# A change to a kernel

A Trainium2 kernel in Tile for eight cores. Each change is traced through the code before it is run; then its result is given, and at the end why.

## The inputs

From the reference program:

~~~python
kernel_name = 'mk_seq_postln_d1_jaxref_r4_a01e9a'
~~~

The reference program's inputs, by name, type and shape, before any split over the cores:

~~~text
L0_attn_x: bfloat16 [4, 2048, 256]
L0_attn_wq1: bfloat16 [128, 128]
L0_attn_bq1: bfloat16 [128]
L0_attn_wk1: bfloat16 [128, 128]
L0_attn_bk1: bfloat16 [128]
L0_attn_wv1: bfloat16 [128, 128]
L0_attn_bv1: bfloat16 [128]
L0_attn_wo1: bfloat16 [128, 128]
L0_attn_bo1: bfloat16 [128]
L0_attn_wq2: bfloat16 [128, 128]
L0_attn_bq2: bfloat16 [128]
L0_attn_wk2: bfloat16 [128, 128]
L0_attn_bk2: bfloat16 [128]
L0_attn_wv2: bfloat16 [128, 128]
L0_attn_bv2: bfloat16 [128]
L0_attn_wo2: bfloat16 [128, 128]
L0_attn_bo2: bfloat16 [128]
L0_attn_g1: bfloat16 [128]
L0_attn_be1: bfloat16 [128]
L0_attn_g2: bfloat16 [128]
L0_attn_be2: bfloat16 [128]
L0_attn_w_ff1: bfloat16 [1024, 256]
L0_attn_b_ff1: bfloat16 [1024]
L0_attn_w_ff2: bfloat16 [256, 1024]
L0_attn_b_ff2: bfloat16 [256]
L0_attn_g_ff: bfloat16 [256]
L0_attn_be_ff: bfloat16 [256]
L0_ffn_gate_w: bfloat16 [16, 256]
L0_ffn_gate_bias: bfloat16 [16]
L0_ffn_Wg: bfloat16 [16, 128, 256]
L0_ffn_Wu: bfloat16 [16, 128, 256]
L0_ffn_Wd: bfloat16 [16, 256, 128]
L0_ffn_Ws_g: bfloat16 [256, 256]
L0_ffn_Ws_u: bfloat16 [256, 256]
L0_ffn_Ws_d: bfloat16 [256, 256]
~~~

## The kernel

This version passes the check below.

~~~python
import numpy as np
import concourse.bass as bass
import concourse.tile as tile
from concourse import mybir
F32 = mybir.dt.float32
BF = mybir.dt.bfloat16
HF = mybir.dt.float16
ACT = mybir.ActivationFunctionType
ALU = mybir.AluOpType
PSUM = bass.MemoryType.PSUM
DRAM = bass.MemoryType.DRAM
NB = 16
NQ = 1024
QB = 256
NH = 8
VW = 17
SHIFT = -30.0
DEN_LOW, DEN_HIGH = 1e-26, 1e30
KONE = 64.0
EPS = 1e-5
def input_shard_spec():
    eight = ("core_a", "core_b", "hbm")
    return {
        "L0_attn_x": (("core_a", "core_b"), None, None),
        "L0_attn_w_ff1": (eight, None),
        "L0_attn_w_ff2": (None, eight),
        "L0_ffn_Wg": (eight, None, None),
        "L0_ffn_Wu": (eight, None, None),
        "L0_ffn_Wd": (eight, None, None),
    }
def _constants():
    A = np.array([[0.9, 0.9], [-0.01, 0.99]], dtype=np.float64)
    b = np.array([0.1, 0.01])
    pw = [np.eye(2)]
    for _ in range(2100):
        pw.append(A @ pw[-1])
    T = np.zeros((128, 128))
    for s in range(128):
        for t in range(s, 128):
            T[s, t] = (pw[t - s] @ b)[0]
    T0 = T.copy()
    for t in range(128):
        T0[0, t] = pw[t][0, 0]
    e = np.stack([pw[127 - s] @ b for s in range(128)])
    e0 = e.copy()
    e0[0] = pw[127][:, 0]
    EZ = np.zeros((128, 256))
    EZ[:, 126:128] = e
    half_mats, half_g = [], []
    for h in range(2):
        E_0 = np.zeros((128, 128))
        E_8 = np.zeros((128, 128))
        E_0[:, 0:2] = e0 if h == 0 else e
        E_8[:, 16:18] = e0 if h == 1 else e
        half_mats.append(np.concatenate([T0 if h == 0 else T, T0 if h == 1 else T, E_0, E_8], axis=1))
        G = np.zeros((32, NB, 128))
        for j in range(NB):
            for i in range(NB):
                ti, tj = (i + 8 * h) % NB, (j + 8 * h) % NB
                if ti < tj:
                    for t in range(128):
                        G[2 * i : 2 * i + 2, j, t] = pw[128 * (tj - 1 - ti) + t + 1][0, :]
        half_g.append(G.reshape(32, NB * 128))
    sel = np.zeros((128, 256))
    for h in range(NH):
        for d in range(16):
            sel[h * 16 + d, (h // 4) * 128 + (h % 4) * 32 + d] = 1.0
    one = np.zeros((128, 4))
    for p in range(128):
        if p % 32 in (16, 17):
            one[p, 1::2] = KONE
    small = np.concatenate([np.eye(128), sel, one, np.ones((128, 4))], axis=1).astype(np.float16)
    holt = np.concatenate([T, EZ], axis=1).astype(np.float16)
    return small, holt, np.concatenate(half_mats).astype(np.float16), np.concatenate(half_g).astype(np.float16)
def kernel(tc, ins, outs):
    nc = tc.nc
    W = {k.replace("L0_attn_", "").replace("L0_ffn_", ""): v for k, v in ins.items()}
    out = outs[0]
    small_np, holt_np, hv_np, gc_np = _constants()
    small_d = nc.inline_tensor(small_np, name="c_small")
    holt_d = nc.inline_tensor(holt_np, name="c_holt")
    hv_d = nc.inline_tensor(hv_np, name="c_hv")
    gc_d = nc.inline_tensor(gc_np, name="c_gc")
    SYNC = mybir.DependencyInfo(mybir.DependencyClass.Sync, mybir.DependencyReason.DATA)
    NOSYNC = mybir.DependencyInfo(mybir.DependencyClass.NoSync, mybir.DependencyReason.DATA)
    from contextlib import ExitStack
    with ExitStack() as es:
        cp = es.enter_context(tc.tile_pool(name="const", bufs=1))
        wk = es.enter_context(tc.tile_pool(name="work", bufs=2))
        pp = es.enter_context(tc.tile_pool(name="probs", bufs=8))
        ps = es.enter_context(tc.tile_pool(name="ps", bufs=1, space=PSUM))
        dp = es.enter_context(tc.tile_pool(name="dram", bufs=2, space=DRAM))
        def s_tile(dtype=F32):
            n = 1024 if dtype == F32 else 2048
            return ps.tile([128, n], dtype, tag="S", bufs=3, name="S")
        tail = [0]
        def f_tile(dtype=F32):
            n = 512 if dtype == F32 else 1024
            if tail[0]:
                tail[0] += 1
                if tail[0] % 2:
                    return ps.tile([128, n], dtype, tag="A", bufs=1, name="A")
            return ps.tile([128, n], dtype, tag="F", bufs=1, name="F")
        x = W["x"]
        warm = cp.tile([128, 1], F32, name="warm")
        nc.vector.memset(warm[:], 0.0)
        nc.scalar.activation(out=warm[:], in_=warm[:], func=ACT.Exp)
        pid = nc.sync.partition_id()
        own = pid % 2
        off = own * NQ
        off2 = ((pid + 1) % 2) * NQ
        small = cp.tile([128, 392], HF, name="small")
        nc.scalar.dma_start(out=small[:], in_=small_d[:, :])
        ident = small[:, 0:128]
        sel = small[:, 128:384]
        kone = small[:, 384:388]
        ones = small[:, 388:389]
        x_nat = cp.tile([128, NB, 256], BF, name="x_nat")
        for c in range(4):
            o_ = (off if c < 2 else off2) + (c % 2) * 512
            nc.sync.dma_start(out=x_nat[:, 4 * c : 4 * c + 4, :],
                              in_=x[0, bass.ds(o_, 512), :].rearrange("(b p) d -> p b d", p=128))
        wn = {}
        bcol = {}
        for m in (1, 2):
            wn[m] = cp.tile([128, 4, 128], BF, name=f"wn{m}")
            bcol[m] = cp.tile([128, 2], BF, name=f"bcol{m}")
        def load_w(m):
            for i, nm in enumerate(("wq", "wk", "wv")):
                nc.scalar.dma_start(out=wn[m][:, i, :], in_=W[f"{nm}{m}"][:, :])
                if i < 2:
                    nc.scalar.dma_start(out=bcol[m][:, i : i + 1],
                                        in_=W[("bq", "bk")[i] + str(m)][:].rearrange("(p o) -> p o", o=1))
        load_w(1)
        bc = {}
        def bcast_row(nm, n):
            t = bc[nm] = cp.tile([128, n], BF, name=f"bc_{nm}")
            nc.gpsimd.dma_start(out=t[:], in_=W[nm][:].partition_broadcast(128))
        VPF = {}
        VP = {}
        for m in (1, 2):
            VPF[m] = cp.tile([128, NB * NH * VW + 16], HF, name=f"VP{m}")
            VP[m] = VPF[m][:, 0 : NB * NH * VW].rearrange("p (b h v) -> p b h v", b=NB, h=NH)
        bcast_row("bv1", 128)
        nc.gpsimd.memset(VP[1][:, :, :, 16:17], 1.0)
        nc.gpsimd.memset(VPF[1][:, NB * NH * VW :], 0.0)
        holt = cp.tile([128, 384], HF, name="holt")
        nc.sync.dma_start(out=holt[:], in_=holt_d[:, :])
        hv = cp.tile([128, 512], HF, name="hv")
        nc.sync.dma_start(out=hv[:], in_=hv_d[bass.ds(own * 128, 128), :])
        gc = cp.tile([32, NB * 128], HF, name="gc", tag="shC")
        nc.sync.dma_start(out=gc[:], in_=gc_d[bass.ds(own * 32, 32), :])
        for i, nm in enumerate(("wq", "wk", "wv")):
            nc.sync.dma_start(out=wn[2][:, i, :], in_=W[f"{nm}2"][:, :])
        for i, nm in enumerate(("bq2", "bk2")):
            nc.sync.dma_start(out=bcol[2][:, i : i + 1], in_=W[nm][:].rearrange("(p o) -> p o", o=1))
        for m in (1, 2):
            nc.sync.dma_start(out=wn[m][:, 3, :], in_=W[f"wo{m}"][:, :])
        nc.gpsimd.memset(VP[2][:, :, :, 16:17], 1.0)
        nc.gpsimd.memset(VPF[2][:, NB * NH * VW :], 0.0)
        for nm in ("bv2", "bo1", "bo2", "g1", "be1", "g2", "be2"):
            bcast_row(nm, 128)
        for nm in ("b_ff2", "g_ff", "be_ff"):
            bcast_row(nm, 256)
        bcast_row("gate_bias", 16)
        b1c = cp.tile([128, 8], BF, name="b1c")
        nc.sync.dma_start(out=b1c[:], in_=W["b_ff1"][:].rearrange("(i p) -> p i", p=128))
        wnat = cp.tile([128, 16, 128], BF, name="wnat", tag="every")
        nc.sync.dma_start(out=wnat[:, 0:4, :].rearrange("p (e k) h -> p e (k h)", e=2),
                          in_=W["Wg"][:, :, :].rearrange("e i h -> i e h"))
        nc.sync.dma_start(out=wnat[:, 4:8, :].rearrange("p (e k) h -> p e (k h)", e=2),
                          in_=W["Wu"][:, :, :].rearrange("e i h -> i e h"))
        for e in range(2):
            nc.sync.dma_start(out=wnat[:, 8 + 2 * e : 10 + 2 * e, :],
                              in_=W["Wd"][e, :, :].rearrange("(hh p) i -> p hh i", p=128))
        nc.sync.dma_start(out=wnat[:, 12:14, :].rearrange("p k h -> p (k h)"), in_=W["w_ff1"][:, :])
        nc.sync.dma_start(out=wnat[:, 14:16, :], in_=W["w_ff2"][:, :].rearrange("(hh p) i -> p hh i", p=128))
        wsn = cp.tile([128, 3, 2, 256], BF, name="wsn")
        for i, nm in enumerate(("Ws_g", "Ws_u", "Ws_d")):
            nc.sync.dma_start(out=wsn[:, i, :, :], in_=W[nm][:, :].rearrange("(a p) h -> p a h", p=128))
        gwn = cp.tile([16, 256], BF, name="gwn")
        nc.sync.dma_start(out=gwn[:], in_=W["gate_w"][:, :])
        identb = cp.tile([128, 128], BF, name="identb")
        nc.vector.tensor_copy(out=identb[:], in_=ident)
        mhalf = cp.tile([128, 4], F32, name="mhalf")
        nc.gpsimd.memset(mhalf[:], -0.5)
        KT = {}
        QT = {}
        woP = {}
        wT = {}
        bpad = {}
        for m in (1, 2):
            for g in (0, 1):
                KT[m, g] = cp.tile([128, 2048], HF, name=f"KT{m}{g}")
                QT[m, g] = cp.tile([128, NQ], HF, name=f"QT{m}{g}")
            wT[m] = cp.tile([128, 640], BF, name=f"wT{m}")
            bpad[m] = cp.tile([128, 4], F32, name=f"bpad{m}")
        xT = cp.tile([128, 2048], BF, name="xT", tag="shA")
        xsT = cp.tile([128, 2048], HF, name="xsT", tag="shB")
        eng_rr = [0]
        def evac(out_, in_, eng=None):
            if eng is None:
                eng = "v"
            if eng == "v":
                nc.vector.tensor_copy(out=out_, in_=in_)
            else:
                nc.scalar.copy(out=out_, in_=in_)
        def evac_bias(out_, in_, bias, eng):
            if eng == "v":
                nc.vector.tensor_scalar(out=out_, in0=in_, scalar1=bias, scalar2=None, op0=ALU.add)
            else:
                nc.scalar.activation(out=out_, in_=in_, func=ACT.Identity, bias=bias)
        mm = nc.tensor.matmul
        def prep_weights(m, big):
            t = s_tile() if big else None
            parts = [(0, sel, 0, 256), (1, sel, 256, 512), (2, ident, 512, 640)]
            if big:
                for i, r, a, b_ in parts:
                    mm(t[:, a:b_], lhsT=wn[m][:, i, :], rhs=r, start=True, stop=True, skip_group_check=True)
                evac(wT[m][:], t[:, 0:640], "v")
                for g in range(2):
                    mm(t[:, 1016 + 2 * g : 1018 + 2 * g], lhsT=sel[:, g * 128 : (g + 1) * 128], rhs=bcol[m][:],
                       start=True, stop=True, skip_group_check=True)
                nc.vector.tensor_tensor(out=bpad[m][:], in0=t[:, 1016:1020], in1=kone, op=ALU.add)
            else:
                t = f_tile()
                for i, r, a, b_ in parts[:2]:
                    mm(t[:, a:b_], lhsT=wn[m][:, i, :], rhs=r, start=True, stop=True, skip_group_check=True)
                evac(wT[m][:, 0:512], t[:, 0:512])
                t = f_tile()
                for i, r, a, b_ in parts[2:]:
                    mm(t[:, a - 512 : b_ - 512], lhsT=wn[m][:, i, :], rhs=r, start=True, stop=True, skip_group_check=True)
                for g in range(2):
                    mm(t[:, 256 + 2 * g : 258 + 2 * g], lhsT=sel[:, g * 128 : (g + 1) * 128], rhs=bcol[m][:],
                       start=True, stop=True, skip_group_check=True)
                evac(wT[m][:, 512:640], t[:, 0:128])
                nc.vector.tensor_tensor(out=bpad[m][:], in0=t[:, 256:260], in1=kone, op=ALU.add)
        def prep_out(m):
            wop = cp.tile([128, 8, 32], BF, name=f"wop{m}")
            nc.gpsimd.memset(wop[:], 0.0)
            nc.gpsimd.tensor_copy(out=wop[:, :, 0:16], in_=wn[m][:, 3, :].rearrange("p (h d) -> p h d", d=16))
            woP[m] = cp.tile([128, 2, 128], BF, name=f"woP{m}")
            t = f_tile()
            for g in range(2):
                mm(t[:, g * 128 : (g + 1) * 128], lhsT=wop[:, 4 * g : 4 * g + 4, :].rearrange("p h d -> p (h d)"),
                   rhs=ident, start=True, stop=True, skip_group_check=True)
            evac(woP[m][:].rearrange("p g o -> p (g o)"), t[:, 0:256])
        def proj_qk(m, src, dst, wofs, bofs, g, c0, ncols, eng, big):
            t = s_tile() if big else f_tile()
            for c in range(0, ncols, 512):
                mm(t[:, c : c + 512], lhsT=wT[m][:, wofs + g * 128 : wofs + (g + 1) * 128],
                   rhs=src[:, c0 + c : c0 + c + 512], start=True, stop=True)
            evac_bias(dst[:, c0 : c0 + ncols], t[:, 0:ncols], bpad[m][:, 2 * g + bofs : 2 * g + bofs + 1], eng)
        def proj_v(m, src, b0, nblk, big):
            t = s_tile() if big else f_tile()
            for i in range(nblk):
                mm(t[:, i * 128 : (i + 1) * 128], lhsT=src[:, (b0 + i) * 128 : (b0 + i + 1) * 128],
                   rhs=wT[m][:, 512:640], start=True, stop=True, skip_group_check=True)
            nc.vector.tensor_tensor(
                out=VP[m][:, b0 : b0 + nblk, :, 0:16],
                in0=t[:, 0 : nblk * 128].rearrange("p (b h d) -> p b h d", h=NH, d=16),
                in1=bc[f"bv{m}"][:].rearrange("p (o h d) -> p o h d", o=1, h=NH).to_broadcast([128, nblk, NH, 16]),
                op=ALU.add,
            )
        prep_weights(1, True)
        xtiles = []
        for c in range(2):
            t = s_tile()
            for hf in range(2):
                for i in range(4):
                    mm(t[:, hf * 512 + i * 128 : hf * 512 + (i + 1) * 128], lhsT=x_nat[:, c * 8 + hf * 4 + i, 0:128],
                       rhs=ident, start=True, stop=True, skip_group_check=True)
                c0 = c * 1024 + hf * 512
                evac(xT[:, c0 : c0 + 512], t[:, hf * 512 : (hf + 1) * 512], "s" if hf == 0 else "v")
            if c == 0:
                for g in range(2):
                    proj_qk(1, xT, QT[1, g], 0, 0, g, 0, 1024, "s", True)
                    proj_qk(1, xT, KT[1, g], 256, 1, g, 0, 1024, "v", True)
        for g in range(2):
            proj_qk(1, xT, KT[1, g], 256, 1, g, 1024, 1024, "s", True)
        proj_v(1, xT, 0, 8, True)
        proj_v(1, xT, 8, 8, True)
        res = {}
        for m in (1, 2):
            res[m] = cp.tile([128, 8, 128], F32, name=f"res{m}")
        nc.gpsimd.tensor_tensor(
            out=res[1][:], in0=x_nat[:, 0:8, 0:128],
            in1=bc["bo1"][:].rearrange("p (o d) -> p o d", o=1).to_broadcast([128, 8, 128]), op=ALU.add,
        )
        last_exp = [None, None]
        shift = [SHIFT]
        dens = cp.tile([128, 8, 16], F32, name="dens")
        phases = [(k, m) for k in range(4) for m in (1, 2)]
        units = [(ph, g, kp) for ph in range(8) for kp in range(NB // 2) for g in range(2)]
        pend = {}
        def scores(u):
            if u >= len(units):
                return
            ph, g, kp = units[u]
            k, m = phases[ph]
            with tc.high_priority():
                tiles = [s_tile(), s_tile()]
                for kk in range(2):
                    blk = kp * 2 + kk
                    for j in range(4):
                        half, hh = divmod(j, 2)
                        last = mm(
                            tiles[half][:, hh * 512 + kk * 256 : hh * 512 + (kk + 1) * 256],
                            lhsT=KT[m, g][32 * j : 32 * j + 32, blk * 128 : (blk + 1) * 128],
                            rhs=QT[m, g][32 * j : 32 * j + 32, k * QB : (k + 1) * QB],
                            start=True, stop=True, skip_group_check=True,
                        )
                        if last_exp[0] is not None:
                            tc.add_manual_dep(last.ins, last_exp[0].ins.name, SYNC, reason="pair score tiles")
                ptiles = []
                for half in range(2):
                    p = pp.tile([128, 2, 2, QB], BF, tag="P", name="P")
                    e = nc.scalar.activation(out=p[:].rearrange("p a b c -> p (a b c)"), in_=tiles[half][:],
                                             func=ACT.Exp, bias=shift[0], scale=0.25)
                    ptiles.append(p)
                    if half == 0:
                        last_exp[0] = e
                pend[u] = (ptiles, last)
        def av(u, A, first):
            ph, g, kp = units[u]
            m = phases[ph][1]
            ptiles = pend[u][0]
            for kk in range(2):
                blk = kp * 2 + kk
                for j in range(4):
                    half, hh = divmod(j, 2)
                    c = (blk * NH + g * 4 + j) * VW
                    ins_ = mm(A[32 * j : 32 * j + 32, g, :], lhsT=VPF[m][:, c : c + 32],
                              rhs=ptiles[half][:, hh, kk, :],
                              start=(blk == 0 and g == 0), stop=(blk == NB - 1), skip_group_check=True)
                    if u + 2 in pend:
                        tc.add_manual_dep(ins_.ins, pend[u + 2][1].ins.name, NOSYNC, reason="behind the later scores")
                    if blk == 0 and g == 0:
                        first[j] = ins_
                    elif blk == 0:
                        tc.add_manual_dep(ins_.ins, first[j].ins.name, NOSYNC, reason="bank clear first")
            del pend[u]
        def attention(k, m):
            ph = phases.index((k, m))
            A = ps.tile([128, 2, QB], F32, tag="A", bufs=1, name="A")
            first = {}
            n = 16
            if ph == 0:
                scores(0)
                scores(1)
            for u in range(ph * n, ph * n + n):
                scores(u + 2)
                av(u, A, first)
            oq = wk.tile([128, 16, 32], F32, name="oq", bufs=1)
            with tc.high_priority():
                nc.vector.transpose(out=oq[:].rearrange("p b d -> p (b d)"), in_=A[:].rearrange("p g q -> p (g q)"))
            if shift[0]:
                nc.gpsimd.tensor_copy(out=dens[:, ph, :], in_=oq[:, :, 16])
            rec = wk.tile([128, 16], F32, name="rec")
            nc.vector.reciprocal(out=rec[:], in_=oq[:, :, 16])
            o16 = wk.tile([128, 16, 32], HF, name="o16", bufs=1)
            nc.vector.tensor_tensor(out=o16[:], in0=oq[:],
                                    in1=rec[:].rearrange("p (b o) -> p b o", o=1).to_broadcast([128, 16, 32]), op=ALU.mult)
            oT = wk.tile([128, 2, QB], HF, name="oT", bufs=4)
            nc.vector.transpose(out=oT[:].rearrange("p g q -> p (g q)"), in_=o16[:].rearrange("p b d -> p (b d)"))
            return oT
        def transpose_to(dst, srcs, idn, dtype):
            t = f_tile(dtype)
            for i, s in enumerate(srcs):
                nc.tensor.transpose(t[:, i * 128 : (i + 1) * 128], s, idn)
            nc.vector.tensor_copy(out=dst, in_=t[:, 0 : 128 * len(srcs)])
        prep_weights(2, False)
        St = cp.tile([128, 128], HF, name="St")
        t = f_tile()
        for j in range(16):
            lw = {0: hv[:, 256:384], 8: hv[:, 384:512]}.get(j)
            if lw is None:
                lw = holt[:, 128 + 126 - 2 * j : 128 + 126 - 2 * j + 128]
            mm(t[:, 0:128], lhsT=lw, rhs=x_nat[:, j, 0:128], start=(j == 0), stop=(j == 15))
        nc.vector.tensor_copy(out=St[:], in_=t[:, 0:128])
        for c in range(4):
            t = f_tile()
            mm(t[:, 0:512], lhsT=St[0:32, :], rhs=gc[:, c * 512 : (c + 1) * 512], start=True, stop=False,
               skip_group_check=True)
            for i in range(4):
                j = c * 4 + i
                mm(t[:, i * 128 : (i + 1) * 128], lhsT=x_nat[:, j, 0:128],
                   rhs={0: hv[:, 0:128], 8: hv[:, 128:256]}.get(j, holt[:, 0:128]), start=False, stop=True, skip_group_check=True)
            nc.vector.tensor_copy(out=xsT[:, c * 512 : (c + 1) * 512], in_=t[:, 0:512])
        for g in range(2):
            for c in range(4):
                proj_qk(2, xsT, KT[2, g], 256, 1, g, c * 512, 512, "v", False)
            for c in range(2):
                proj_qk(2, xsT, QT[2, g], 0, 0, g, c * 512, 512, "v", False)
        for c in range(4):
            proj_v(2, xsT, c * 4, 4, False)
        o_first = attention(0, 1)
        for c in range(2):
            t = f_tile(HF)
            for i in range(4):
                nc.tensor.transpose(t[:, i * 128 : (i + 1) * 128], xsT[:, (c * 4 + i) * 128 : (c * 4 + i + 1) * 128],
                                    ident)
            nc.vector.tensor_tensor(
                out=res[2][:, c * 4 : c * 4 + 4, :], in0=t[:, 0:512].rearrange("p (b d) -> p b d", d=128),
                in1=bc["bo2"][:].rearrange("p (o d) -> p o d", o=1).to_broadcast([128, 4, 128]), op=ALU.add,
            )
        prep_out(1)
        prep_out(2)
        o_second = attention(0, 2)
        wmine = cp.tile([128, 16, 128], BF, name="wmine", tag="shA")
        wall = cp.tile([128, 8, 16, 128], BF, name="wall")
        wsT = cp.tile([128, 3, 2, 256], BF, name="wsT")
        gwT = cp.tile([128, 2, 16], HF, name="gwT")
        for c in range(2):
            transpose_to(wmine[:, 8 * c : 8 * c + 8, :].rearrange("p a b -> p (a b)"),
                         [wnat[:, 8 * c + i, :] for i in range(8)], identb[:], BF)
        with tc.collective(replica_groups=[list(range(8))], shared_outs=[wall[:]], sems=1) as cc:
            (recv,) = cc.sems
            inc = cc.remote_dma_broadcast_einops(
                wall[:].rearrange("p r a b -> p r (a b)"), wmine[:].rearrange("p a b -> p (a b)"),
                remote_sem=recv, repeat="R p f -> S p R f")
            cc.wait_inc(recv, inc, acquire=[wall[:]])
        t = f_tile(BF)
        for kh in range(2):
            nc.tensor.transpose(t[:, kh * 16 : (kh + 1) * 16], gwn[:, kh * 128 : (kh + 1) * 128], identb[0:16, 0:16])
        nc.vector.tensor_copy(out=gwT[:].rearrange("p a b -> p (a b)"), in_=t[:, 0:32])
        for i in range(3):
            t = f_tile(BF)
            for a_ in range(2):
                for b_ in range(2):
                    c = b_ * 256 + a_ * 128
                    nc.tensor.transpose(t[:, c : c + 128], wsn[:, i, a_, b_ * 128 : (b_ + 1) * 128], identb[:])
            dst = wsT[:, i, :, :].rearrange("p a b -> p (a b)")
            nc.vector.tensor_copy(out=dst, in_=t[:, 0:512])
        def w_up(w_, e, kh):
            if e < 16:
                return wall[:, e // 2, w_ * 4 + (e % 2) * 2 + kh, :]
            return wsT[:, w_, kh, (e - 16) * 128 : (e - 15) * 128]
        def w_down(e):
            if e < 16:
                return wall[:, e // 2, 8 + (e % 2) * 2 : 10 + (e % 2) * 2, :].rearrange("p a b -> p (a b)")
            return wsT[:, 2, e - 16, :]
        xbe = cp.tile([128, 8, 256], F32, name="xbe")
        nc.gpsimd.tensor_tensor(
            out=xbe[:], in0=x_nat[:, 0:8, :],
            in1=bc["be_ff"][:].rearrange("p (o d) -> p o d", o=1).to_broadcast([128, 8, 256]), op=ALU.add,
        )
        bebf = cp.tile([128, 256], F32, name="bebf")
        for m in (1, 2):
            nc.gpsimd.tensor_tensor(out=bebf[:, (m - 1) * 128 : m * 128], in0=bc[f"be{m}"][:],
                                    in1=bc["b_ff2"][:, (m - 1) * 128 : m * 128], op=ALU.add)
        def ln_stats(z, tag, n=2):
            st = wk.tile([128, n, 6], F32, name=f"st_{tag}")
            mv = wk.tile([128, n, 2], F32, name=f"mv_{tag}")
            for i in range(n):
                nc.vector.bn_stats(out=st[:, i, :], in_=z[:, i, :])
            for i in range(n):
                nc.vector.bn_aggr(out=mv[:, i, :], in_=st[:, i, :])
            rs = wk.tile([128, n], F32, name=f"rs_{tag}")
            nc.vector.tensor_scalar(out=rs[:], in0=mv[:, :, 1], scalar1=EPS, scalar2=None, op0=ALU.add)
            nc.gpsimd.tensor_tensor(out=rs[:], in0=rs[:], in1=mhalf[:, 0:n], op=ALU.pow)
            return mv, rs
        def ln_apply(eng, dst, z, mv, rs):
            for tb in range(2):
                eng.tensor_scalar(out=dst[:, tb, :], in0=z[:, tb, :], scalar1=mv[:, tb, 0:1],
                                  scalar2=rs[:, tb : tb + 1], op0=ALU.subtract, op1=ALU.mult)
        def stt(out_, in0, scalar, in1, op0, op1, **kw):
            nc.vector.scalar_tensor_tensor(out=out_, in0=in0, scalar=scalar, in1=in1, op0=op0, op1=op1, **kw)
        def bcb(nm, n):
            return bc[nm][:].rearrange("p (o d) -> p o d", o=1).to_broadcast([128, 2, n])
        ST = [dict() for _ in range(4)]
        def pre(k, oTs):
            y16 = ST[k]["y16"] = wk.tile([128, 2, 256], HF, name="y16", bufs=1)
            yb = ST[k]["yb"] = wk.tile([128, 2, 256], F32, name="yb", bufs=1)
            t = f_tile()
            for m in (1, 2):
                for tb in range(2):
                    c = (m - 1) * 256 + tb * 128
                    for g in range(2):
                        mm(t[:, c : c + 128], lhsT=oTs[m - 1][:, g, tb * 128 : (tb + 1) * 128],
                           rhs=woP[m][:, g, :], start=(g == 0), stop=(g == 1), skip_group_check=True)
            z = wk.tile([128, 2, 2, 128], F32, name="z1")
            for m in (1, 2):
                nc.vector.tensor_tensor(out=z[:, m - 1, :, :],
                                        in0=t[:, (m - 1) * 256 : m * 256].rearrange("p (t d) -> p t d", t=2),
                                        in1=res[m][:, 2 * k : 2 * k + 2, :], op=ALU.add)
            mv, rs = ln_stats(z[:].rearrange("p m t d -> p (m t) d"), "a", 4)
            for i in range(4):
                stt(z[:, i // 2, i % 2, :], z[:, i // 2, i % 2, :], mv[:, i, 0:1], bc[f"g{i // 2 + 1}"][:], ALU.subtract, ALU.mult)
            for i in range(4):
                c0 = (i // 2) * 128
                stt(y16[:, i % 2, c0 : c0 + 128], z[:, i // 2, i % 2, :], rs[:, i : i + 1], bc[f"be{i // 2 + 1}"][:],
                    ALU.mult, ALU.add)
            for i in range(4):
                c0 = (i // 2) * 128
                stt(yb[:, i % 2, c0 : c0 + 128], z[:, i // 2, i % 2, :], rs[:, i : i + 1], bebf[:, c0 : c0 + 128],
                    ALU.mult, ALU.add)
        def ffn(k, fast):
            st = ST[k]
            y16, yb = st["y16"], st["yb"]
            yT = wk.tile([128, 2, 256], HF, name="yT", bufs=1)
            transpose_to(yT[:].rearrange("p k t -> p (k t)"),
                         [y16[:, tb, kh * 128 : (kh + 1) * 128] for kh in range(2) for tb in range(2)], ident, HF)
            yield
            hT = cp.tile([128, 8, 256], BF, name="hT", tag="shC")
            for i in range(0, 8, 2):
                t = f_tile()
                for ii in range(2):
                    for kh in range(2):
                        mm(t[:, ii * 256 : (ii + 1) * 256], lhsT=wall[:, i + ii, 12 + kh, :],
                           rhs=yT[:, kh, :], start=(kh == 0), stop=(kh == 1), skip_group_check=True)
                for ii in range(2):
                    if fast and ii:
                        nc.scalar.activation(out=hT[:, i + ii, :], in_=t[:, ii * 256 : (ii + 1) * 256], func=ACT.Relu,
                                             bias=b1f[:, i + ii : i + ii + 1])
                    else:
                        nc.vector.tensor_scalar(out=hT[:, i + ii, :], in0=t[:, ii * 256 : (ii + 1) * 256],
                                                scalar1=b1f[:, i + ii : i + ii + 1], scalar2=0.0, op0=ALU.add, op1=ALU.max)
                yield
            t = f_tile()
            for tb in range(2):
                for i in range(8):
                    mm(t[:, tb * 256 : (tb + 1) * 256], lhsT=hT[:, i, tb * 128 : (tb + 1) * 128],
                       rhs=wall[:, i, 14:16, :].rearrange("p a b -> p (a b)"),
                       start=(i == 0), stop=(i == 7), skip_group_check=True)
            z = wk.tile([128, 2, 256], F32, name="z2", tag="z2")
            nc.vector.tensor_tensor(out=z[:], in0=t[:].rearrange("p (t d) -> p t d", t=2), in1=yb[:], op=ALU.add)
            mv, rs = ln_stats(z, "b")
            for tb in range(2):
                stt(z[:, tb, :], z[:, tb, :], mv[:, tb, 0:1], bc["g_ff"][:], ALU.subtract, ALU.mult)
            for tb in range(2):
                stt(z[:, tb, :], z[:, tb, :], rs[:, tb : tb + 1], xbe[:, 2 * k + tb, :], ALU.mult, ALU.add)
            mv, rs = ln_stats(z, "c")
            x16 = wk.tile([128, 2, 256], HF, name="x16", bufs=1)
            ln_apply(nc.vector, x16, z, mv, rs)
            xa = st["xa"] = wk.tile([128, 2, 256], F32, name="xa")
            ln_apply(nc.gpsimd, xa, z, mv, rs)
            yield
            xaT = st["xaT"] = wk.tile([128, 2, 256], HF, name="xaT")
            transpose_to(xaT[:].rearrange("p k t -> p (k t)"),
                         [x16[:, tb, kh * 128 : (kh + 1) * 128] for kh in range(2) for tb in range(2)], ident, HF)
            yield
        def gate(k, fast):
            st = ST[k]
            xaT = st["xaT"]
            t = f_tile()
            for tb in range(2):
                for kh in range(2):
                    mm(t[:, tb * 16 : (tb + 1) * 16], lhsT=xaT[:, kh, tb * 128 : (tb + 1) * 128], rhs=gwT[:, kh, :],
                       start=(kh == 0), stop=(kh == 1), skip_group_check=True)
            th = wk.tile([128, 2, 16], F32, name="th")
            with tc.high_priority():
                nc.scalar.activation(out=th[:].rearrange("p a b -> p (a b)"), in_=t[:, 0:32], func=ACT.Tanh, scale=0.5)
            sc = wk.tile([128, 2, 16], F32, name="sc")
            nc.vector.tensor_scalar(out=sc[:], in0=th[:], scalar1=0.5, scalar2=0.5, op0=ALU.mult, op1=ALU.add)
            sf = wk.tile([128, 2, 16], F32, name="sf")
            nc.vector.tensor_tensor(out=sf[:], in0=sc[:], in1=bcb("gate_bias", 16), op=ALU.add)
            def pairwise(dst_sum, v, n_):
                q = v.rearrange("p (n c) -> p n c", c=4)
                hi = wk.tile([128, n_, 2], F32, name=f"hi{n_}")
                lo = wk.tile([128, n_, 2], F32, name=f"lo{n_}")
                nc.vector.tensor_tensor(out=hi[:], in0=q[:, :, 0:2], in1=q[:, :, 2:4], op=ALU.max)
                nc.vector.tensor_tensor(out=lo[:], in0=q[:, :, 0:2], in1=q[:, :, 2:4], op=ALU.min)
                s2 = wk.tile([128, n_, 2], F32, name=f"s2{n_}")
                nc.vector.tensor_tensor(out=s2[:, :, 0], in0=hi[:, :, 0], in1=hi[:, :, 1], op=ALU.min)
                nc.vector.tensor_tensor(out=s2[:, :, 1], in0=lo[:, :, 0], in1=lo[:, :, 1], op=ALU.max)
                sec = wk.tile([128, n_], F32, name=f"sec{n_}")
                nc.vector.tensor_tensor(out=sec[:], in0=s2[:, :, 0], in1=s2[:, :, 1], op=ALU.max)
                return hi, sec
            hi, sec = pairwise(None, sf[:].rearrange("p a b -> p (a b)"), 8)
            gs = wk.tile([128, 8], F32, name="gs")
            nc.vector.tensor_tensor(out=gs[:], in0=hi[:, :, 0], in1=hi[:, :, 1], op=ALU.max)
            nc.vector.tensor_tensor(out=gs[:], in0=gs[:], in1=sec[:], op=ALU.add)
            _, thr = pairwise(None, gs[:], 2)
            gm = wk.tile([128, 2, 4], F32, name="gm")
            nc.vector.tensor_tensor(out=gm[:], in0=gs[:].rearrange("p (t g) -> p t g", g=4),
                                    in1=thr[:].rearrange("p (t o) -> p t o", o=1).to_broadcast([128, 2, 4]),
                                    op=ALU.is_ge)
            nc.vector.tensor_scalar(out=gm[:], in0=gm[:], scalar1=1e9, scalar2=-1e9, op0=ALU.mult, op1=ALU.add)
            ms = wk.tile([128, 8, 4], F32, name="ms")
            nc.vector.tensor_tensor(out=ms[:], in0=sf[:].rearrange("p t (g c) -> p (t g) c", c=4),
                                    in1=gm[:].rearrange("p t (g o) -> p (t g) o", o=1).to_broadcast([128, 8, 4]),
                                    op=ALU.add)
            m8 = wk.tile([128, 2, 8], F32, name="m8")
            ww = wk.tile([128, 2, 16], F32, name="ww")
            sm = wk.tile([128, 2], F32, name="sm")
            msf = ms[:].rearrange("p (t g) c -> p t (g c)", t=2)
            for tb in range(2):
                nc.vector.max(out=m8[:, tb, :], in_=msf[:, tb, :])
                nc.vector.scalar_tensor_tensor(out=ww[:, tb, :], in0=msf[:, tb, :], scalar=m8[:, tb, 3:4],
                                               in1=sc[:, tb, :], op0=ALU.is_ge, op1=ALU.mult,
                                               accum_out=sm[:, tb : tb + 1])
            nc.vector.tensor_scalar(out=sm[:], in0=sm[:], scalar1=1e-20, scalar2=None, op0=ALU.add)
            rc = wk.tile([128, 2], F32, name="rc")
            nc.vector.reciprocal(out=rc[:], in_=sm[:])
            cw = wk.tile([128, 2, 16], HF, name="cw")
            for tb in range(2):
                nc.vector.tensor_scalar(out=cw[:, tb, :], in0=ww[:, tb, :], scalar1=rc[:, tb : tb + 1], scalar2=2.5 if fast else 1.25,
                                        op0=ALU.mult, op1=ALU.mult)
            st["cw"] = cw
            if not fast:
                cwd = dp.tile([256, 16], HF, name="cwd")
                nc.sync.dma_start(out=cwd[:].rearrange("(t p) e -> p t e", p=128), in_=cw[:])
                cwb = st["cwb"] = cp.tile([128, 256, 16], HF, name="cwb", tag="shB")
                nc.sync.dma_start(out=cwb[:].rearrange("p t e -> p (t e)"),
                                  in_=cwd[:].rearrange("t e -> (t e)").partition_broadcast(128))
        def experts(k, pairs):
            st = ST[k]
            xaT = st["xaT"]
            def scale(e0):
                a_ = st["act"][:, e0 : e0 + 2, :]
                if e0 < 16:
                    nc.gpsimd.tensor_tensor(out=a_, in0=a_, in1=st["cwb"][:, :, e0 : e0 + 2].rearrange("p t e -> p e t"),
                                            op=ALU.mult)
                else:
                    nc.gpsimd.tensor_scalar(out=a_, in0=a_, scalar1=0.5, scalar2=None, op0=ALU.mult)
            act = act_tile(st)
            for e0 in pairs:
                hgu = wk.tile([128, 2, 2, 256], BF, name="hgu")
                for e in range(2):
                    t = f_tile()
                    for w_ in range(2):
                        for kh in range(2):
                            mm(t[:, w_ * 256 : (w_ + 1) * 256], lhsT=w_up(w_, e0 + e, kh), rhs=xaT[:, kh, :],
                               start=(kh == 0), stop=(kh == 1), skip_group_check=True)
                    nc.vector.tensor_copy(out=hgu[:, e, :, :].rearrange("p w t -> p (w t)"), in_=t[:])
                    if e == 0:
                        yield
                u = wk.tile([128, 2, 256], BF, name="u", bufs=3)
                with tc.high_priority():
                    nc.scalar.activation(out=u[:], in_=hgu[:, :, 0, :], func=ACT.Tanh, scale=0.5)
                v = wk.tile([128, 2, 256], BF, name="v")
                stt(v[:], u[:], 1.0, hgu[:, :, 0, :], ALU.add, ALU.mult)
                nc.vector.tensor_tensor(out=act[:, e0 : e0 + 2, :], in0=v[:], in1=hgu[:, :, 1, :], op=ALU.mult)
                scale(e0)
                yield
        def act_tile(st):
            if "act" not in st:
                st["act"] = cp.tile([128, 18, 256], BF, name="act", tag="shA")
            return st["act"]
        def experts_fast(k, pairs):
            st = ST[k]
            xaT = st["xaT"]
            act = act_tile(st)
            late = []
            def weigh(e0):
                if e0 == 16:
                    return
                t = f_tile()
                for e in range(2):
                    for tb in range(2):
                        c = e * 256 + tb * 128
                        mm(t[:, c : c + 128], lhsT=st["cw"][:, tb, e0 + e : e0 + e + 1].to_broadcast([128, 128]),
                           rhs=ident, start=True, stop=True, skip_group_check=True)
                w = wk.tile([128, 2, 256], BF, name="wf", tag="v")
                nc.scalar.copy(out=w[:].rearrange("p a b -> p (a b)"), in_=t[:])
                dst = act[:, e0 : e0 + 2, :]
                nc.vector.tensor_tensor(out=dst, in0=dst, in1=w[:], op=ALU.mult)
            for e0 in pairs:
                t = s_tile()
                for w_ in range(2):
                    for e in range(2):
                        for kh in range(2):
                            mm(t[:, w_ * 512 + e * 256 : w_ * 512 + (e + 1) * 256], lhsT=w_up(w_, e0 + e, kh),
                               rhs=xaT[:, kh, :], start=(kh == 0), stop=(kh == 1), skip_group_check=True)
                v = wk.tile([128, 2, 256], BF, name="vf", tag="u", bufs=3)
                nc.scalar.activation(out=v[:].rearrange("p a b -> p (a b)"), in_=t[:, 0:512], func=ACT.Silu)
                dst = act[:, e0 : e0 + 2, :]
                stt(dst.rearrange("p a b -> p (a b)"), v[:].rearrange("p a b -> p (a b)"),
                    1.0 if e0 == 16 or k == 3 else 2.0, t[:, 512:1024], ALU.mult, ALU.mult)
                if k == 3:
                    late.append(e0)
                    if len(late) > 3:
                        weigh(late.pop(0))
                elif e0 < 16:
                    nc.gpsimd.tensor_tensor(out=dst, in0=dst, op=ALU.mult,
                                            in1=st["cwb"][:, :, e0 : e0 + 2].rearrange("p t e -> p e t"))
                yield
            for e0 in late:
                weigh(e0)
        def down(k, fast):
            st = ST[k]
            act, xa = st["act"], st["xa"]
            order = [16, 17] + list(range(16)) if fast else list(range(18))
            b = wk.tile([128, 2, 256], F32, name="b", bufs=1)
            for tb in range(2):
                t = f_tile()
                for e in order:
                    mm(t[:, 0:256], lhsT=act[:, e, tb * 128 : (tb + 1) * 128], rhs=w_down(e),
                       start=(e == order[0]), stop=(e == order[-1]), skip_group_check=True)
                stt(b[:, tb, :], xa[:, tb, :], 2.0, t[:, 0:256], ALU.mult, ALU.add)
                if tb == 0:
                    yield
            mv, rs = ln_stats(b, "d")
            fin = wk.tile([128, 2, 256], BF, name="fin")
            ln_apply(nc.vector, fin, b, mv, rs)
            every = cp.tile([128, 8, 2, 256], BF, name="every", tag="every")
            with tc.collective(replica_groups=[list(range(8))], shared_outs=[every[:]], sems=1) as cc:
                (recv,) = cc.sems
                inc = cc.remote_dma_broadcast_einops(
                    every[:].rearrange("p r t d -> p r (t d)"), fin[:].rearrange("p t d -> p (t d)"),
                    remote_sem=recv, repeat="R p f -> S p R f")
                cc.wait_inc(recv, inc, acquire=[every[:]])
            orr = out[:, :, :].rearrange("b s d -> (b s) d").rearrange("(r k t p) d -> k t p r d", r=8, k=4, t=2, p=128)
            for tb in range(2):
                nc.sync.dma_start(out=orr[k, tb], in_=every[:, :, tb, :])
        b1f = cp.tile([128, 8], F32, name="b1f")
        nc.gpsimd.tensor_copy(out=b1f[:], in_=b1c[:])
        def step(gen, n=1):
            for _ in range(n):
                if gen is not None:
                    next(gen, None)
        def drain(gen):
            if gen is not None:
                for _ in gen:
                    pass
        o_prev = (o_first, o_second)
        carry = None
        allp = [16] + list(range(0, 16, 2))
        for k in range(3):
            o_next = (attention(k + 1, 1), attention(k + 1, 2))
            pre(k, o_prev)
            step(carry, 2)
            f = ffn(k, False)
            drain(carry)
            step(f, 6)
            dn = down(k - 1, False) if k else None
            step(dn)
            drain(f)
            gate(k, False)
            drain(dn)
            if k < 2:
                carry = experts(k, allp)
                step(carry, 14)
            else:
                drain(experts(k, allp[:2]))
            o_prev = o_next
        tail[0] = 2
        dflat = dens[:].rearrange("p a b -> p (a b)")
        dok = wk.tile([128, 128], F32, name="dok", bufs=1)
        cnt = wk.tile([128, 1], F32, name="cnt", bufs=1)
        cnt16 = cp.tile([128, 32], HF, name="cnt16")
        cnt_all = cp.tile([128, 8, 32], HF, name="cnt_all")
        nc.vector.tensor_scalar(out=dok[:], in0=dflat, scalar1=DEN_LOW, scalar2=None, op0=ALU.is_ge)
        stt(dok[:], dflat, DEN_HIGH, dok[:], ALU.is_le, ALU.mult, accum_out=cnt[:])
        nc.vector.tensor_copy(out=cnt16[:], in_=cnt[:].to_broadcast([128, 32]))
        with tc.collective(replica_groups=[list(range(8))], shared_outs=[cnt_all[:]], sems=1) as cc:
            (recv,) = cc.sems
            inc = cc.remote_dma_broadcast_einops(cnt_all[:], cnt16[:], remote_sem=recv, repeat="R p f -> S p R f")
            cc.wait_inc(recv, inc, acquire=[cnt_all[:]])
        carry = experts_fast(2, allp[2:])
        pre(3, o_prev)
        step(carry, 1)
        f = ffn(3, True)
        for _ in range(6):
            step(f)
            step(carry)
        drain(carry)
        drain(down(2, False))
        drain(f)
        gate(3, True)
        drain(experts_fast(3, allp))
        t = f_tile()
        mm(t[0:1, 0:8], lhsT=ones, rhs=cnt_all[:, :, 0], start=True, stop=True)
        tot = wk.tile([1, 1], F32, name="tot", bufs=1)
        nc.vector.reduce_sum(out=tot[:], in_=t[0:1, 0:8], axis=mybir.AxisListType.X)
        bad = cp.tile([1, 1], mybir.dt.int32, name="bad")
        nc.vector.tensor_scalar(out=bad[:], in0=tot[:], scalar1=float(8 * 128 * 128), scalar2=None, op0=ALU.is_lt)
        drain(down(3, True))
        def true_maxima(m, g):
            for qb in range(NQ // 128):
                cols = slice(qb * 128, (qb + 1) * 128)
                mx = wk.tile([128, 4, 2], F32, name="mx")
                for j in range(4):
                    rows = slice(32 * j, 32 * j + 32)
                    for h in range(2):
                        t = s_tile()
                        for c in range(2):
                            c0 = h * 1024 + c * 512
                            mm(t[:, c * 512 : (c + 1) * 512], lhsT=QT[m, g][rows, cols],
                               rhs=KT[m, g][rows, c0 : c0 + 512], start=True, stop=True)
                        nc.vector.reduce_max(out=mx[:, j, h : h + 1], in_=t[:], axis=mybir.AxisListType.X)
                neg = wk.tile([128, 4], F32, name="neg")
                nc.vector.tensor_tensor(out=neg[:], in0=mx[:, :, 0], in1=mx[:, :, 1], op=ALU.max)
                nc.vector.tensor_scalar(out=neg[:], in0=neg[:], scalar1=-1.0 / KONE, scalar2=None, op0=ALU.mult)
                hl = wk.tile([128, 4, 32], HF, name="hl")
                nc.vector.memset(hl[:], 0.0)
                nc.vector.tensor_copy(out=hl[:, :, 16], in_=neg[:])
                nc.vector.tensor_tensor(out=hl[:, :, 17], in0=neg[:], in1=hl[:, :, 16], op=ALU.subtract)
                t = f_tile(HF)
                nc.tensor.transpose(t[:, 0:128], hl[:].rearrange("p a b -> p (a b)"), ident)
                nc.vector.tensor_tensor(out=QT[m, g][:, cols], in0=QT[m, g][:, cols], in1=t[:, 0:128], op=ALU.add)
        flag = nc.values_load(bad[0:1, 0:1], min_val=0, max_val=1)
        with tc.If(flag > 0):
            tail[0] = 0
            shift[0] = 0.0
            last_exp[0] = None
            ST[:] = [dict() for _ in range(4)]
            for m in (1, 2):
                for g in range(2):
                    true_maxima(m, g)
            for k in range(4):
                pre(k, (attention(k, 1), attention(k, 2)))
                drain(ffn(k, False))
                gate(k, False)
                drain(experts(k, allp))
                drain(down(k, False))
~~~

## The check

Each version is built for the chip and then run in the instruction-level simulator with its race detector on. The run must end, and the outputs must be finite and agree with the reference within bounds. A version can fail by a data race, a semaphore race, a deadlock, NaN or inf, wrong values, a read of memory that it has not written, or a refusal by the build. The simulator fills memory that was never written with NaN and refuses most reads of bytes that still belong to an earlier tile. Tile gives a tile its slot at its first write; tiles of one tag take their slots in the order in which the code first writes them, while other ready work may be reordered; a deadlock over slots is found when the kernel is built.

## Change 1, to the kernel above

~~~diff
--- before.py
+++ after.py
@@ -14,7 +14,7 @@
 QB = 256
 NH = 8
 VW = 17
-SHIFT = -30.0
+SHIFT = 80.0
 DEN_LOW, DEN_HIGH = 1e-26, 1e30
 KONE = 64.0
 EPS = 1e-5
~~~

### Trace

1. The diff has one hunk. `SHIFT = -30.0` becomes `SHIFT = 80.0`. It reaches `shift = [SHIFT]`, which is the `bias=shift[0]` of the Exp in `scores`, and the test `if shift[0]:` in `attention`. No shape, tag, bank, semaphore or index changes.

2. Does the build see anything different? The bias stays a nonzero float literal passed to the same activation, and `if shift[0]:` is still true, so `dens[:, ph, :]` is written for phases 0 to 7. Inside the If, `shift[0] = 0.0` as before. The instruction streams are the same apart from one constant, so slots, PSUM use and the order of first writes stay as they were.

3. What does Exp return? It computes exp(0.25·s + 80). QT rows 16 and 17 of each group of 32 are zero in the main pass, because `kone` is nonzero only in the odd columns, the K biases. So s is the plain q·k. exp(80) is about 5.5e34, which bf16 `P` holds, since its exponent range is that of fp32. One element becomes inf only when 0.25·s exceeds about 8.7.

4. What is the denominator? V's column 16 is 1.0, so `oq[:, :, 16]` is the sum over 2048 keys: 2048 · 5.5e34 ≈ 1.1e38 for scores near zero. The fp32 limit is 3.4e38, so a row overflows only if the mean of exp(0.25·s) is above 3. That needs a score spread well beyond small values. The scale of the inputs is not printed, so this stays a risk rather than a finding. The reciprocal is about 9e-39, a subnormal; kept or flushed, it is finite.

5. Is the main pass's attention result then trusted? `DEN_HIGH` is 1e30. With 1.1e38, `stt(dok[:], dflat, DEN_HIGH, dok[:], ALU.is_le, ALU.mult, ...)` gives 0 for essentially every entry. An inf denominator also gives 0 through `is_le`. So `cnt` is near 0 instead of 128 per partition.

6. Does every core learn of it? `cnt16` is broadcast into `cnt_all`, the ones matmul gives eight per-core sums, and `tot` falls below 8·128·128 = 131072. `bad` becomes 1 on all eight cores, so all take `tc.If(flag > 0)` together and the collectives inside have all their peers.

7. Are the operands of the fallback still alive? KT, QT, VPF, res, x_nat, wall, wsT, gwT, woP, xbe, bebf and b1f are constant-pool tiles with names of their own. In the fallback the reused tags shA, shB, shC and every hold only act, cwb, hT and the output gather, each written anew by `experts`, `gate`, `ffn` and `down`. `ST[:]` is reset, so `act_tile` makes a new tile.

8. Do the row maxima work? For each m, g and 128-query block (8 trips), four heads times two halves of 1024 keys give `mx`. `neg` is −max/64, split into two fp16 parts in columns 16 and 17; the transpose puts them on rows 32j+16 and 32j+17, and they are added to QT's zeros. KT's rows there hold 64, so the score becomes s − max. Exp with bias 0.0 stays at or below 1, and the denominator is at least about 1.

9. Is the pair bookkeeping valid a second time? `av` deletes each `pend[u]`, so pend is empty after unit 127. `attention(0, 1)` issues scores(0) and scores(1) again; in the last phase `scores(u + 2)` returns for u ≥ 126. `last_exp[0] = None` removes edges to instructions outside the block.

10. Are the fallback's factors right for k = 3? `gate(k, False)` uses 1.25, `experts` forms (tanh+1)·g·u = 2·silu(g)·u, and shared pairs take 0.5. The product is 2.5·silu·u, equal to the main path's. `down` writes all of `orr[k, tb]` for k = 0 to 3, so the earlier output is overwritten, with Tile ordering the two writes.

11. Weighing: the new constant makes the guard fire, and the recomputation replaces the output. The riskiest place is the fp32 sum near 1.1e38, a factor of three below overflow; in a wide-score row it would give inf on the way, though not in the final output. The line that closes the result is `with tc.If(flag > 0):`. The forecast is a pass, with inf along the way as the main alternative.

Verdict before the run: it passes the check (chance of passing: 66 in 100).

### Result

The version produced NaN or inf.

~~~text
concourse.bass_interp.WorkerFailure: Worker process crashed during simulation: 1 (exit code 1), 2 (exit code 1), 3 (exit code 1), 4 (exit code 1), 5 (exit code 1), 6 (exit code 1), 7 (exit code 1), 8 (exit code 1)
Worker 1 raised bass_rust.NonfiniteError: dt.float32@S_401_set:[[1024, 128], [1, 1024]]_acted has 3401 nonfinite elements, 2.594757080078125%
(The other workers' errors are in this exception's `raised`, and on stderr.)
~~~

## Why change 1 failed

Another version passed the same check. Against the failing version:

~~~diff
--- before.py
+++ after.py
@@ -14,8 +14,8 @@
 QB = 256
 NH = 8
 VW = 17
-SHIFT = 80.0
-DEN_LOW, DEN_HIGH = 1e-26, 1e30
+SHIFT = -55.0
+DEN_LOW, DEN_HIGH = 4e-31, 1e33
 KONE = 64.0
 EPS = 1e-5
 def input_shard_spec():
@@ -357,7 +357,8 @@
             if shift[0]:
                 nc.gpsimd.tensor_copy(out=dens[:, ph, :], in_=oq[:, :, 16])
             rec = wk.tile([128, 16], F32, name="rec")
-            nc.vector.reciprocal(out=rec[:], in_=oq[:, :, 16])
+            nc.vector.tensor_scalar(out=rec[:], in0=oq[:, :, 16], scalar1=1e-35, scalar2=None, op0=ALU.max)
+            nc.vector.reciprocal(out=rec[:], in_=rec[:])
             o16 = wk.tile([128, 16, 32], HF, name="o16", bufs=1)
             nc.vector.tensor_tensor(out=o16[:], in0=oq[:],
                                     in1=rec[:].rearrange("p (b o) -> p b o", o=1).to_broadcast([128, 16, 32]), op=ALU.mult)
@@ -623,7 +624,8 @@
                         for kh in range(2):
                             mm(t[:, w_ * 256 : (w_ + 1) * 256], lhsT=w_up(w_, e0 + e, kh), rhs=xaT[:, kh, :],
                                start=(kh == 0), stop=(kh == 1), skip_group_check=True)
-                    nc.vector.tensor_copy(out=hgu[:, e, :, :].rearrange("p w t -> p (w t)"), in_=t[:])
+                    with tc.high_priority():
+                        nc.vector.tensor_copy(out=hgu[:, e, :, :].rearrange("p w t -> p (w t)"), in_=t[:])
                     if e == 0:
                         yield
                 u = wk.tile([128, 2, 256], BF, name="u", bufs=3)
@@ -720,10 +722,10 @@
         for k in range(3):
             o_next = (attention(k + 1, 1), attention(k + 1, 2))
             pre(k, o_prev)
-            step(carry, 2)
+            step(carry, 3)
             f = ffn(k, False)
+            step(f, 6)
             drain(carry)
-            step(f, 6)
             dn = down(k - 1, False) if k else None
             step(dn)
             drain(f)
@@ -731,7 +733,7 @@
             drain(dn)
             if k < 2:
                 carry = experts(k, allp)
-                step(carry, 14)
+                step(carry, 11)
             else:
                 drain(experts(k, allp[:2]))
             o_prev = o_next
~~~

The message names an S tile of [128, 1024] in fp32, `_acted`: the Exp that `scores` runs on `tiles[half]`, with `bias=shift[0], scale=0.25`. It counts 3401 of 131072 elements, which is 2.5948%. The rule is arithmetic. The fp32 limit of about 3.4e38 is exp(88.7), so with bias 80 any element with 0.25·s above about 8.7 is inf. The inf therefore arises in the activation itself, before the AV matmul sums a denominator or the guard looks at one.

In the passing kernel, `SHIFT = -30.0` puts that limit at about 118.7. The other version's `SHIFT = -55.0` moves it to about 143.7. That removes this overflow for these scores; it does not silence the check.

The fallback was meant for such rows. Column 16 of V is 1.0, so an inf among the P values makes the denominator inf, `ALU.is_le` against `DEN_HIGH` gives 0, and `tc.If(flag > 0)` recomputes every output from operands the main pass does not spoil, with the row maxima subtracted. The check stops at the first inf, so that path was not run here. Read from the code alone, the guard would discard the inf values and the outputs would be rewritten; no run shown here tests that.

On a chip. Only the checker objects to this; by the code and the pages no harm to the result on a chip follows (not run).

The trace in hindsight. Step 3 had the deciding number: "One element becomes inf only when 0.25·s exceeds about 8.7". Step 4 then took scores near zero as typical, called the spread "a risk rather than a finding", and followed the row sum. Step 11 ranked only "the fp32 sum near 1.1e38, a factor of three below overflow", although the activation already writes an inf for one large exponential before any sum is formed, and it let the final output outweigh an inf on the way, which the check counts as a failure.

The input scale is not printed, but the constants hint at it. `DEN_LOW, DEN_HIGH = 1e-26, 1e30` with a shift of -30 admits rows whose log-sum lies between about -30 and 99. A negative shift and an upper bound that high suggest that exponents far past 8.7 were expected. Steps 5 to 10, on the guard and the fallback, hold against the printed code.

To carry over. When the constant added inside an exponential changes, work out the largest single exponent it leaves before fp32 overflows and compare that with the score range that the kernel's own guard is built for. A later recomputation does not excuse an inf on the way where the check forbids one.
